# A change to a kernel

A Trainium2 kernel in raw Bass. Each change is traced through the code before it is run; then its result is given, and at the end why.

## The inputs

From the reference program:

~~~python
kernel_name = 'mk_conv_seq_d2_conv_nchw512_r2_78c13a'
~~~

The reference program's inputs, by name, type and shape:

~~~text
x: float32 [2, 256, 32, 32]
L0_conv_bn1_g: float32 [256]
L0_conv_bn1_b: float32 [256]
L0_conv_bn2_g: float32 [256]
L0_conv_bn2_b: float32 [256]
L0_conv_qw: float32 [8, 32, 32]
L0_conv_kw: float32 [8, 32, 32]
L0_conv_vw: float32 [8, 32, 32]
L0_conv_out_w: float32 [256, 256]
L0_conv_out_b: float32 [256]
L0_conv_off_dw_w: float32 [32, 1, 6, 6]
L0_conv_off_dw_b: float32 [32]
L0_conv_off_pw_w: float32 [2, 32]
L0_conv_cpb_w1: float32 [2, 64]
L0_conv_cpb_b1: float32 [64]
L0_conv_cpb_w2: float32 [64, 64]
L0_conv_cpb_b2: float32 [64]
L0_conv_cpb_w3: float32 [64, 1]
L0_conv_cpb_b3: float32 [1]
L0_conv_mlp_w1: float32 [1024, 256]
L0_conv_mlp_b1: float32 [1024]
L0_conv_mlp_w2: float32 [256, 1024]
L0_conv_mlp_b2: float32 [256]
L1_conv_W_qkv: float32 [256, 768]
L1_conv_b_qkv: float32 [768]
L1_conv_W_out: float32 [256, 256]
L1_conv_b_out: float32 [256]
~~~

## The kernel

This version passes the check below. Parts that the changes do not touch are left out, as marked.

~~~python
import concourse.bass as bass
from concourse import mybir
from contextlib import ExitStack
import numpy as np
P = 128
B, C, H, W = 2, 256, 32, 32
N = H * W
CT = C // P
T = B * CT
NH, D = 8, 32
G = B * NH
HP = P // D
KD = 8
J = KD * KD
FT = 4 * C // P
TAPS, STRIDE = 6, 4
PADW, PADR = W + 2, 36
CH = 64
HALF = N // 2
NK = N // P
BN_INV = 1.0 / float(np.sqrt(np.float32(1.0 + 1e-5)))
SCALE = D ** -0.5
CHUNKS, STEPS = 8, 64
PARTS_S = [0, 0, 1, 1, 0, 2]
PARTS_W = [0, 1, 0, 1, 2, 0]
NR = len(PARTS_S)
ROWS = 4 * NR + 3
RING = 4
AHEAD2 = 3
AHEAD1 = AHEAD2 + RING
LOG_MAX = 1.5
Q_STACK = [[0, 0, 1, 1], [0, 2, 1, 2]]
K_STACK = [[0, 1, 0, 1], [2, 0, 2, 1]]
VEC = {}
# ... lines 35 to 40 left out
NVEC = _at
def build(nc, d, out):
    fp32, bf16, fp16, fp32r = mybir.dt.float32, mybir.dt.bfloat16, mybir.dt.float16, mybir.dt.float32r
    i32 = mybir.dt.int32
    ALU, ACT, AX = mybir.AluOpType, mybir.ActivationFunctionType, mybir.AxisListType
    ctx = ExitStack()
    with ctx:
        def sb(name, shape, dt=fp32):
            return ctx.enter_context(nc.sbuf_tensor(name, shape, dt))
        def sem(name):
            return ctx.enter_context(nc.semaphore(name))
        def dram(name, shape, dt):
            return nc.dram_tensor(name, shape, dt, kind="Internal").ap()
# ... lines 54 to 59 left out
        ident = sb("ident", [P, P])
        gridj = sb("gridj", [2 * G, J])
        gridq = sb("gridq", [2 * G, W])
        X = sb("X", [P, T, N])
        XN = sb("XN", [P, T, N])
# ... lines 65 to 84 left out
        w1r = sb("w1r", [3, CH])
        w1p = sb("w1p", [3, 3, CH], bf16)
        wl1 = sb("wl1", [P, P], bf16)
        w2bd = sb("w2bd", [P, P])
        w2T = sb("w2T", [P, P])
        w2h, w2l = sb("w2h", [P, P], fp32r), sb("w2l", [P, P], fp32r)
        w3s = sb("w3s", [P, 2], bf16)
        cs = sb("cs", [P, 12])
        sx = sb("sx", [P, G + 1, CHUNKS, W], bf16)
        sy = sb("sy", [P, G + 1, CHUNKS, W], bf16)
        SIM = sb("SIM", [P, G, NK * J])
        big = sb("big", [P, 12, N])
        kvs = sb("kvs", [P, T, J])
        ks = sb("ks", [P, T, J])
        vs = sb("vs", [J, T, P])
        mv = [sb(f"mv{i}", [P, N], bf16) for i in range(2)]
        gb = m1[:, :, :]
        hx = m2[:, 0:4, :].rearrange("p a b -> p (a b)")
        h1h, h1l = sb("h1h", [P, RING, HALF], fp32r), sb("h1l", [P, RING, HALF], fp32r)
        h2 = [big[:, i // 2, HALF * (i % 2):HALF * (i % 2 + 1)] for i in range(RING)]
        h2h = [big[:, 2, 256 * i:256 * (i + 1)].bitcast(fp16) for i in range(RING)]
        h2l = [big[:, 3, 256 * i:256 * (i + 1)].bitcast(fp16) for i in range(RING)]
        smax = sb("smax", [P, HP * NK])
        ssum = sb("ssum", [P, HP * NK])
        srec = sb("srec", [P, HP * NK])
        pos = SIM[0:2 * G, 0:4, :].rearrange("p a b -> p (a b)")
        pp = SIM[0:2 * G, 4:8, :].rearrange("p a b -> p (a b)")
        pn = SIM[0:2 * G, 8:12, :].rearrange("p a b -> p (a b)")
        s3 = SIM[0:2 * G, 12:16, :].rearrange("p a b -> p (a b)")
        xnT = big[:, 0:4, :]
        wsm = big[:, 4:12, :]
        att = [big[0:J, i, :] for i in (0, 1)]
        ao = big[:, 2:6, :]
        hm = big[:, 6:10, :].rearrange("p a b -> p (a b)").rearrange("p (f n) -> p f n", f=FT)
        spt = [gb[0:2 * G, 0, :].bitcast(bf16), gb[0:2 * G, 1, :].bitcast(bf16), m2[0:2 * G, 0:4, :].rearrange("p a b -> p (a b)").bitcast(bf16)]
        ps = ctx.enter_context(nc.psum_tensor("ps", [P, 8 * 512], fp32))
        def bank(i, n=1):
            return ps[:, 512 * i:512 * (i + n)]
        z1 = [bank(i) for i in (0, 1, 5, 6)]
        z2 = [bank(i) for i in (2, 3)]
        def v(name, i=0, n=1):
            a = VEC[name][0] + i
            return vec[:, a:a + n]
# ... lines 128 to 133 left out
        pwl_ready, pw_ready, off_ready, gxy_ready = (sem(x) for x in ("pwl_ready", "pw_ready", "off_ready", "gxy_ready"))
        grid_out, grid_in, w1p_ready, w1_out, w1_in = (sem(x) for x in ("grid_out", "grid_in", "w1p_ready", "w1_out", "w1_in"))
        pn_ready, ln_ready, sparts_ready, s_out, s_in = (sem(x) for x in ("pn_ready", "ln_ready", "sparts_ready", "s_out", "s_in"))
        ws_ready, kv_ready, kv_saved, k_ready, v_ready, k_saved, v_saved = (
            sem(x) for x in ("ws_ready", "kv_ready", "kv_saved", "k_ready", "v_ready", "k_saved", "v_saved"))
        abs_ready, hat_ready = sem("abs_ready"), sem("hat_ready")
        q_copied, qk_ready, qk_saved = sem("q_copied"), sem("qk_ready"), sem("qk_saved")
        mv_ready, z1_ready, h1h_ready, h1l_ready, z2_ready, h2_ready, h2h_ready = (
            sem(x) for x in ("mv_ready", "z1_ready", "h1h_ready", "h1l_ready", "z2_ready", "h2_ready", "h2h_ready"))
        h2l_pool, h2l_dve, bias_ready, bias_saved = (sem(x) for x in ("h2l_pool", "h2l_dve", "bias_ready", "bias_saved"))
        bound_in, bound_ready, w2s_ready, w2sT_ready, w2_ready = (
            sem(x) for x in ("bound_in", "bound_ready", "w2s_ready", "w2sT_ready", "w2_ready"))
        shifted, exped, normed, aT_ready, aT_saved, o_ready, o_saved = (
            sem(x) for x in ("shifted", "exped", "normed", "aT_ready", "aT_saved", "o_ready", "o_saved"))
# ... lines 148 to 158 left out
            sem(x) for x in ("rT_ready", "rT_saved", "fin_ready", "fin_saved", "stored"))
        V = big[:, 0:4, :].rearrange("p a b -> p (a b)").rearrange("p (j n d) -> p j n d", j=NK, n=G)
        RES = big[:, 4:8, :].rearrange("p a b -> p (a b)").rearrange("p (i n d) -> p i n d", i=NK, n=G)
        rT = XN
        PR = [big[:, 8, :], big[:, 9, :]]
        PTS = [big[:, 10, :], big[:, 11, :]]
        F = [SIM[:, 0:2, :].rearrange("p a b -> p (a b)"), SIM[:, 2:4, :].rearrange("p a b -> p (a b)")]
        R = [SIM[:, 4:6, :].rearrange("p a b -> p (a b)"), SIM[:, 6:8, :].rearrange("p a b -> p (a b)")]
        part = [[SIM[:, 8 + 3 * i + a, :].bitcast(bf16) for a in range(3)] for i in range(2)]
        QS = [[SIM[:, 4 * i + a, :].bitcast(bf16) for a in range(2)] for i in range(2)]
        KS = [[SIM[:, 4 * i + 2 + a, :].bitcast(bf16) for a in range(2)] for i in range(2)]
        amax = [sb(f"amax{i}", [P, 1]) for i in range(2)]
        aneg = [sb(f"aneg{i}", [P, 1]) for i in range(2)]
        asum = [sb(f"asum{i}", [P, 1]) for i in range(4)]
        arec = [sb(f"arec{i}", [P, 1]) for i in range(2)]
        out_v = out.rearrange("b (c p) n -> p b c n", p=P)
        x_v = d["x"].rearrange("b (c p) n -> p b c n", p=P)
        block = ctx.enter_context(nc.Block())
        @block.sync
        def _(sp):
            sp.dma_start(vec[:, :], d["vecs"]).then_inc(ld_vec, 16)
            for b in range(B):
                sp.dma_start(X[:, CT * b:CT * (b + 1), :], x_v[:, b]).then_inc(ld_x[b], 16)
            sp.dma_start(ident[:, :], d["ident"]).then_inc(ld_vec, 16)
            sp.dma_start(gridj[:, :], d["gridj"]).then_inc(ld_vec, 16)
            sp.dma_start(gridq[:, :], d["gridq"]).then_inc(ld_vec, 16)
            sp.wait_ge(cleared, 6)
            for w, src in ((qw, "qwT"), (kw, "kwT"), (vw, "vwT")):
                for h in range(HP):
                    sp.dma_start(w[D * h:D * (h + 1), :, D * h:D * (h + 1)],
                                 d[src].rearrange("(t h) c o -> h c t o", h=HP)[h]).then_inc(ld_bd, 16)
            for h in range(2):
                sp.dma_start(w2bd[CH * h:CH * (h + 1), CH * h:CH * (h + 1)], d["cw2"]).then_inc(ld_bd, 16)
# ... lines 192 to 195 left out
            for jh in range(2):
                for c in range(2):
                    for r in range(NR):
                        row = 2 * NR * jh + NR * c + r
                        sp.dma_start(wl1[row:row + 97:32, CH * jh:CH * (jh + 1)],
                                     w1_d[c, PARTS_W[r]:PARTS_W[r] + 1, :].to_broadcast((4, CH))).then_inc(w1_in, 16)
                for a in range(3):
                    sp.dma_start(wl1[4 * NR + a:4 * NR + a + 97:32, CH * jh:CH * (jh + 1)],
                                 w1_d[2, a:a + 1, :].to_broadcast((4, CH))).then_inc(w1_in, 16)
            sp.wait_ge(gxy_ready, 1)
            sp.dma_start(grid_d, gxy[:, :]).then_inc(grid_out, 16)
            sp.wait_ge(sparts_ready, 3)
            for a in range(3):
                sp.dma_start(s_d[a].rearrange("c g n -> (c g) n"), spt[a]).then_inc(s_out, 16)
            sp.wait_ge(s_out, 48)
            sp.wait_ge(cleared, 9 + G + 1)
            sv = s_d.rearrange("a c g (h q n) -> a c h q g n", h=2, q=4)
# ... lines 213 to 220 left out
            sp.dma_start(gb[:, :, :].rearrange("p a b -> p (a b)"),
                         grid_d.rearrange("a b -> (a b)").partition_broadcast(P)).then_inc(grid_in, 16)
            sp.wait_ge(ws_ready, NK)
            sp.wait_ge(q_copied, T)
            for dst, src, n in ((outw, "out_wT", CT), (m1, "m1T", CT), (m2, "m2T", FT), (wqkv, "wqkv", CT), (wout, "wout", CT)):
                sp.dma_start(dst[:, :, :], d[src].rearrange("(t p) n -> p t n", p=P)).then_inc(ld_late, 16)
            sp.dma_start(bv[:, :, :], d["bv"].partition_broadcast(P)).then_inc(ld_late, 16)
            for n in range(2 * T):
                which, t = n // T, n % T
                dst = (q_d, k_d)[which]
                for a, s in enumerate((f_hi, f_mid, f_lo)):
                    sp.wait_ge(s, n + 1)
                    sp.dma_start(dst[a, P * t:P * (t + 1), :], part[n % 2][a]).then_inc(parts_out[n % 2], 16)
            def load_head(i, n):
                for st in range(2):
                    for r in range(HP):
                        sp.dma_start(QS[i][st][D * r:D * (r + 1), :],
                                     q_d[Q_STACK[st][r], bass.ds(n * D, D), :]).then_inc(st_in[i], 16)
                        sp.dma_start(KS[i][st][D * r:D * (r + 1), :],
                                     k_d[K_STACK[st][r], bass.ds(n * D, D), :]).then_inc(st_in[i], 16)
# ... lines 241 to 256 left out
        def _(pool):
# ... lines 258 to 261 left out
            for g in range(G + 1):
                pool.tensor_copy(sx[:, g, :, :], v("one_rows").unsqueeze(2).to_broadcast((P, CHUNKS, W))).then_inc(cleared, 1)
            def spread(i, g, jj):
                shape = (P, H, W)
                pool.tensor_tensor(mv[i][:, :].rearrange("p (a b) -> p a b", a=H),
                                   sx[:, g, jj, :].unsqueeze(1).to_broadcast(shape),
                                   sy[:, g, jj, :].unsqueeze(2).to_broadcast(shape), ALU.add).then_inc(mv_ready, 1)
            pool.wait_ge(q_saved, 2 * T)
            pool.wait_ge(xT_ready, 2 * T)
            for t in range(T):
                row = PADR * t + 1
                pool.tensor_copy(XN[:, t, :].rearrange("p (a b) -> p a b", b=W), qpad[:, row:row + H, 1:1 + W]).then_inc(q_copied, 1)
            pool.wait_ge(s_in, 16 * 4 * NR)
            def low2(m):
                if m % RING != RING - 1:
                    pool.tensor_tensor(h2l[m % RING], h2[m % RING], h2h[m % RING], ALU.subtract).then_inc(h2l_pool, 1)
            spread(0, 0, 0)
            spread(1, 0, 1)
# ... lines 280 to 282 left out
            with pool.Fori(0, G) as g:
                for m in range(AHEAD2, STEPS + AHEAD2):
                    if m % RING != RING - 1:
                        pool.wait_ge(h2h_ready, STEPS * g + m + 1)
                        low2(m)
                    if m % 8 == 5:
                        c = m // 8 + 2
                        pool.wait_ge(z1_ready, STEPS * g + 8 * (c - 1))
                        spread(c % 2, g + c // CHUNKS, c % CHUNKS)
        @block.scalar
        def _(act):
# ... lines 294 to 299 left out
            for r in range(2 * T):
                act.wait_ge(xT_ready, r + 1)
                act.activation(xnT[:, r // 2, HALF * (r % 2):HALF * (r % 2 + 1)], bank(r), ACT.Identity).then_inc(xT_saved, 1)
            act.wait_ge(conv_ready, 1)
            act.activation(gel[:, :, :], conv[:, :, :], ACT.Gelu, bias=v("dw_b")).then_inc(gelu_ready, 1)
            act.wait_ge(pw_ready, 1)
            act.activation(off[:, :], ps[0:2 * G, 0:J], ACT.Tanh).then_inc(off_ready, 1)
            act.wait_ge(pn_ready, 1)
            act.activation(pp, pp, ACT.Ln, bias=1.0).then_inc(ln_ready, 1)
            act.wait_ge(pn_ready, 2)
            act.activation(pn, pn, ACT.Ln, bias=1.0).then_inc(ln_ready, 1)
            act.wait_ge(grid_in, 16)
            for i in range(NK + 1):
# ... lines 313 to 316 left out
            act.wait_ge(kv_ready, 1)
            act.activation(kvs[:, :, :], bank(1)[:, 0:T * J].rearrange("p (t j) -> p t j", t=T), ACT.Identity).then_inc(kv_saved, 1)
            act.wait_ge(k_ready, 1)
            act.activation(ks[:, :, :], bank(2)[:, 0:T * J].rearrange("p (t j) -> p t j", t=T), ACT.Identity,
                           scale=SCALE).then_inc(k_saved, 1)
            act.wait_ge(v_ready, 1)
            act.activation(vs[:, :, :], ps[0:J, 512 * 3:512 * 4].rearrange("p (t o) -> p t o", t=T), ACT.Identity).then_inc(v_saved, 1)
            act.wait_ge(s_out, 48)
            for g in range(G):
                act.wait_ge(qk_ready, g + 1)
                act.activation(SIM[:, g, :], bank(4 + g % 4), ACT.Identity).then_inc(qk_saved, 1)
            def high1(m):
                act.activation(h1h[:, m % RING, :], z1[m % RING], ACT.Relu).then_inc(h1h_ready, 1)
            def relu2(m):
                act.activation(h2[m % RING], z2[m % 2], ACT.Relu, bias=cs[:, 9:10]).then_inc(h2_ready, 1)
            for m in range(RING):
                act.wait_ge(z1_ready, m + 1)
# ... lines 334 to 340 left out
            with act.Fori(0, G) as g:
                for m in range(AHEAD2, STEPS + AHEAD2):
                    act.wait_ge(z2_ready, STEPS * g + m + 1)
                    relu2(m)
                    act.wait_ge(z1_ready, STEPS * g + m + RING + 1)
                    high1(m + RING)
            for t in range(T):
                act.wait_ge(shifted, t + 1)
                act.activation(SIM[:, HP * t:HP * (t + 1), :], SIM[:, HP * t:HP * (t + 1), :], ACT.Exp).then_inc(exped, 1)
            for g in range(G):
                act.wait_ge(aT_ready, g + 1)
                act.activation(att[g % 2], ps[0:J, 1024 * (g % 2):1024 * (g % 2) + N], ACT.Identity).then_inc(aT_saved, 1)
                if g % HP == HP - 1:
                    t = g // HP
                    act.wait_ge(o_ready, t + 1)
                    act.activation(ao[:, t, :], bank(4 + 2 * (t % 2), 2), ACT.Identity).then_inc(o_saved, 1)
            for n in range(T):
                for ct in range(CT):
                    b, hf = n // 2, n % 2
                    act.wait_ge(x1_ready, CT * n + ct + 1)
                    act.activation(XN[:, CT * b + ct, HALF * hf:HALF * (hf + 1)], X[:, CT * b + ct, HALF * hf:HALF * (hf + 1)],
                                   ACT.Identity, scale=sc[:, CT + ct:CT + ct + 1], bias=v("bn2_b", ct)).then_inc(xn2_ready, 1)
            for n in range(T):
                for f in range(FT):
                    act.wait_ge(hid_ready, FT * n + f + 1)
                    act.activation(hm[:, f, :], bank(f % 4), ACT.Gelu, bias=v("mlp_b1", f)).then_inc(hid_saved, 1)
            for n in range(2 * T):
# ... lines 368 to 370 left out
                if n >= 2:
                    act.wait_ge(f_lo, n - 1)
                    act.wait_ge(parts_out[i], 48 * (n // 2))
                act.activation(F[i], bank(2 * i, 2), ACT.Identity, bias=v(("bq", "bk")[which], t % CT)).then_inc(f_ready, 1)
                act.wait_ge(f_ready, n + 1)
                act.activation(part[i][0], F[i], ACT.Copy).then_inc(f_hi, 1)
                act.wait_ge(f_res, n + 1)
                act.activation(part[i][1], R[i], ACT.Copy).then_inc(f_mid, 1)
            with act.Fori(0, G // 2) as k:
                for u in range(16):
# ... lines 381 to 383 left out
                    act.wait_ge(pT_ready, 16 * k + u + 1)
                    act.activation(PTS[u % 2][:, 0:HALF], bank(4), ACT.Identity).then_inc(pTa_saved, 1)
            for n in range(2 * T):
                act.wait_ge(rT_ready, n + 1)
                act.activation(rT[:, n // 2, HALF * (n % 2):HALF * (n % 2 + 1)], bank(n % 4), ACT.Identity).then_inc(rT_saved, 1)
        @block.vector
        def _(dve):
            chain = [0]
            def link(ins):
                chain[0] += 1
                ins.then_inc(dve_chain, 1)
                dve.wait_ge(dve_chain, chain[0])
            dve.wait_ge(ld_vec, 64)
            dve.tensor_scalar(sc[:, 0:CT], v("bn1_g", 0, CT), BN_INV, None, ALU.mult).then_inc(scales_ready, 1)
            dve.tensor_scalar(sc[:, CT:2 * CT], v("bn2_g", 0, CT), BN_INV, None, ALU.mult)
            dve.wait_ge(ld_w1, 16)
            link(dve.tensor_copy(w1p[:, 0, :], w1s[:, :]))
            link(dve.tensor_tensor(w1r[:, :], w1s[:, :], w1p[:, 0, :], ALU.subtract))
            link(dve.tensor_copy(w1p[:, 1, :], w1r[:, :]))
            dve.tensor_tensor(w1p[:, 2, :], w1r[:, :], w1p[:, 1, :], ALU.subtract).then_inc(w1p_ready, 1)
            dve.wait_ge(ld_bd, 16 * (3 * HP + 4))
            link(dve.tensor_scalar(w2h[:, :], w2bd[:, :], -1.0, None, ALU.mult))
            link(dve.tensor_tensor(w2l[:, :], w2bd[:, :], w2h[:, :].bitcast(fp32), ALU.max))
# ... lines 407 to 428 left out
            link(dve.memset(w3s[:, :], 0.0))
            link(dve.tensor_scalar(cs[:, 10:11], v("cw3"), 0.0, None, ALU.is_gt))
            link(dve.tensor_scalar(cs[:, 11:12], v("cw3"), 0.0, None, ALU.is_lt))
            link(dve.tensor_tensor(cs[:, 10:11], cs[:, 10:11], cs[:, 11:12], ALU.subtract))
            for h in range(2):
                a, b = CH * h, CH * (h + 1)
                link(dve.scalar_tensor_tensor(w3s[a:b, h:h + 1], cs[a:b, 7:8], 2.0 ** -14, cs[a:b, 10:11], ALU.mult, ALU.mult))
            dve.wait_ge(w2sT_ready, 1)
            link(dve.tensor_copy(w2h[:, :], bank(0)[:, 0:P]))
            dve.tensor_tensor(w2l[:, :], bank(0)[:, 0:P], w2h[:, :].bitcast(fp32), ALU.subtract).then_inc(w2_ready, 1)
            dve.wait_ge(cleared, 8)
            for h in range(HP):
                for t in range(T):
# ... lines 442 to 465 left out
            link(dve.tensor_tensor(pos.rearrange(r3, j=J), gridq[:, :].unsqueeze(1).to_broadcast(shape),
                                   npos[:, :].unsqueeze(2).to_broadcast(shape), ALU.subtract))
            dve.tensor_scalar(pp, pos, 0.0, None, ALU.max).then_inc(pn_ready, 1)
            dve.tensor_scalar(pn, pos, -1.0, 0.0, ALU.mult, ALU.max).then_inc(pn_ready, 1)
            dve.wait_ge(ln_ready, 2)
            link(dve.tensor_tensor(s3, pp, pn, ALU.subtract))
            link(dve.tensor_copy(spt[0], s3))
            link(dve.tensor_tensor(pos, s3, spt[0], ALU.subtract))
            link(dve.tensor_copy(spt[1], pos))
            dve.tensor_tensor(spt[2], pos, spt[1], ALU.subtract).then_inc(sparts_ready, 3)
            dve.wait_ge(hat_ready, 1)
            for k in range(NK):
                dve.wait_ge(hat_ready, k + 2)
                dve.tensor_tensor(wsm[:, k, :], wsm[:, k, :], hx[:, :], ALU.mult).then_inc(ws_ready, 1)
            def low1(m):
                dve.scalar_tensor_tensor(h1l[:, m % RING, :], z1[m % RING], 0.0, h1h[:, m % RING, :].bitcast(fp32),
                                         ALU.max, ALU.subtract).then_inc(h1l_ready, 1)
            def high2(m):
                dve.tensor_copy(h2h[m % RING], h2[m % RING]).then_inc(h2h_ready, 1)
            dve.wait_ge(qk_saved, G)
            dve.sem_inc(bias_saved, 1)
            for m in range(RING):
                dve.wait_ge(h1h_ready, m + 1)
                low1(m)
            for m in range(AHEAD2):
                dve.wait_ge(h2_ready, m + 1)
                high2(m)
                dve.wait_ge(h1h_ready, m + RING + 1)
                low1(m + RING)
            with dve.Fori(0, G) as g:
                for m in range(AHEAD2, STEPS + AHEAD2):
                    dve.wait_ge(h2_ready, STEPS * g + m + 1)
                    high2(m)
                    dve.wait_ge(h1h_ready, STEPS * g + m + RING + 1)
                    low1(m + RING)
                    if m % RING == RING - 1:
                        dve.wait_ge(h2h_ready, STEPS * g + m + 1)
                        dve.tensor_tensor(h2l[m % RING], h2[m % RING], h2h[m % RING], ALU.subtract).then_inc(h2l_dve, 1)
                dve.wait_ge(bias_ready, g + 1)
                dve.tensor_tensor(SIM[:, g, :], bank(4), SIM[:, g, :], ALU.add).then_inc(bias_saved, 1)
            dve.wait_ge(bias_saved, G + 1)
            for t in range(T):
                s = SIM[:, HP * t:HP * (t + 1), :].rearrange("p g (i j) -> p (g i) j", j=J)
                shape = (P, HP * NK, J)
                link(dve.tensor_reduce(smax[:, :], s, AX.X, ALU.max))
                link(dve.tensor_scalar(smax[:, :], smax[:, :], v("cb3"), None, ALU.add))
                dve.scalar_tensor_tensor(s, s, v("cb3"), smax[:, :].unsqueeze(2).to_broadcast(shape),
                                         ALU.add, ALU.subtract).then_inc(shifted, 1)
                dve.wait_ge(exped, t + 1)
                link(dve.tensor_reduce(ssum[:, :], s, AX.X, ALU.add))
                link(dve.reciprocal(srec[:, :], ssum[:, :]))
                dve.tensor_tensor(s, s, srec[:, :].unsqueeze(2).to_broadcast(shape), ALU.mult).then_inc(normed, 1)
            for n in range(T):
                b, hf = n // 2, n % 2
                for ct in range(CT):
                    r = CT * n + ct
                    xs = X[:, CT * b + ct, HALF * hf:HALF * (hf + 1)]
                    dve.wait_ge(y_ready, r + 1)
                    dve.scalar_tensor_tensor(xs, bank(r % 4), v("out_b", ct), xs, ALU.add, ALU.add).then_inc(x1_ready, 1)
            for n in range(T):
                b, hf = n // 2, n % 2
                for ct in range(CT):
# ... lines 528 to 530 left out
                    dve.wait_ge(xn2_ready, r + 1)
                    dve.scalar_tensor_tensor(xs, bank(4 + r % 4), v("mlp_b2", ct), xs, ALU.add, ALU.add).then_inc(x2_ready, 1)
            for n in range(2 * NK):
                b, jt = n // NK, n % NK
                dve.wait_ge(vv_ready, n + 1)
                dve.tensor_tensor(V[:, jt, NH * b:NH * (b + 1), :], bank(4 + n % 4)[:, 0:C].rearrange("p (n d) -> p n d", d=D),
                                  bv[:, :, :], ALU.add).then_inc(vv_saved, 1)
            for n in range(2 * T):
                i = n % 2
                dve.wait_ge(f_hi, n + 1)
                dve.tensor_tensor(R[i], F[i], part[i][0], ALU.subtract).then_inc(f_res, 1)
                dve.wait_ge(f_mid, n + 1)
                dve.tensor_tensor(part[i][2], R[i], part[i][1], ALU.subtract).then_inc(f_lo, 1)
            dve.sem_inc(oo_saved, 1)
            with dve.Fori(0, G // 2) as k:
                def move(u):
                    dve.wait_ge(pT_ready, 16 * k + u + 1)
                    dve.tensor_copy(PTS[u % 2][:, HALF:N], bank(5)).then_inc(pTd_saved, 1)
                def norm(u):
                    dve.wait_ge(oo_ready, 16 * k + u + 1)
                    dve.reciprocal(arec[u % 2][:, :], asum[u % 4][:, :]).then_inc(rec_done, 1)
                    dve.wait_ge(rec_done, 16 * k + u + 1)
                    dve.tensor_scalar(RES[:, u % NK, 2 * k + u // NK, :], bank(6 + u % 2)[:, 0:D], arec[u % 2][:, :], None,
                                      ALU.mult).then_inc(oo_saved, 1)
                for u in range(16):
                    dve.wait_ge(sc_ready, 16 * k + u + 1)
                    dve.tensor_reduce(amax[u % 2][:, :], bank(2 * (u % 2), 2), AX.X, ALU.max).then_inc(max_done, 1)
                    dve.wait_ge(max_done, 16 * k + u + 1)
                    dve.tensor_scalar(aneg[u % 2][:, :], amax[u % 2][:, :], -SCALE, None, ALU.mult).then_inc(mx_ready, 1)
                    if u >= 1:
                        move(u - 1)
# ... lines 562 to 566 left out
            for n in range(2 * T):
                b, ct, hf = n // 4, n // 2 % 2, n % 2
                xs = X[:, CT * b + ct, HALF * hf:HALF * (hf + 1)]
                dve.wait_ge(fin_ready, n + 1)
                dve.scalar_tensor_tensor(xs, bank(4 + n % 4), v("b_out", ct), xs, ALU.add, ALU.add).then_inc(fin_saved, 1)
        @block.tensor
        def _(pe):
            pe.wait_ge(bound_in, 1)
            pe.matmul(bank(0)[:, 0:1], w2l[:, :].bitcast(fp32), cs[:, 4:5], start=True, stop=True).then_inc(bound_ready, 1)
            pe.wait_ge(w2s_ready, 1)
            pe.wait_ge(ld_vec, 64)
            pe.transpose(bank(0)[:, 0:P], w2T[:, :], ident[:, :]).then_inc(w2sT_ready, 1)
            pe.wait_ge(w2_ready, 1)
            for t in range(T):
                pe.wait_ge(xn_ready, t + 1)
                for hf in range(2):
                    pe.matmul(bank(2 * t + hf), qw[:, t % CT, :], XN[:, t, HALF * hf:HALF * (hf + 1)],
                              start=True, stop=True).then_inc(q_ready, 1)
            pe.wait_ge(ld_vec, 64)
            for r in range(2 * T):
# ... lines 587 to 608 left out
            for t in range(T):
                last = pe.matmul(bank(2)[:, J * t:J * (t + 1)], kw[:, t % CT, :], kvs[:, t, :], start=True, stop=True)
            last.then_inc(k_ready, 1)
            for t in range(T):
                last = pe.matmul(ps[0:J, 512 * 3 + P * t:512 * 3 + P * (t + 1)], kvs[:, t, :], vw[:, t % CT, :], start=True, stop=True)
            last.then_inc(v_ready, 1)
            pe.wait_ge(k_saved, 1)
            pe.wait_ge(q_copied, T)
            for g in range(G):
                t, h = g // HP, g % HP
                if g >= 4:
                    pe.wait_ge(qk_saved, g - 3)
                for i in range(NK):
                    last = pe.matmul(bank(4 + g % 4)[:, J * i:J * (i + 1)], XN[D * h:D * (h + 1), t, P * i:P * (i + 1)],
                                     ks[D * h:D * (h + 1), t, :], start=True, stop=True)
                last.then_inc(qk_ready, 1)
            def layer1(m, g):
                c, q, hf = m // 8, m % 8 // 2, m % 2
                if m % 8 == 0:
                    pe.wait_ge(mv_ready, CHUNKS * g + c + 1)
                pe.matmul(z1[m % RING], wl1[32 * q:32 * q + ROWS, :], mv[c % 2][32 * q:32 * q + ROWS, HALF * hf:HALF * (hf + 1)],
                          start=True, stop=True).then_inc(z1_ready, 1)
            def layer2(m, g):
                pe.wait_ge(h1l_ready, STEPS * g + m + 1)
                pe.matmul(z2[m % 2], w2h[:, :], h1h[:, m % RING, :], start=True, stop=False)
                pe.matmul(z2[m % 2], w2h[:, :], h1l[:, m % RING, :], start=False, stop=False)
                pe.matmul(z2[m % 2], w2l[:, :], h1h[:, m % RING, :], start=False, stop=True).then_inc(z2_ready, 1)
            def layer3(m, g):
                c, q, hf = m // 8, m % 8 // 2, m % 2
                if m % RING == RING - 1:
                    pe.wait_ge(h2l_dve, STEPS // RING * g + (m + 1) // RING)
                else:
                    pe.wait_ge(h2l_pool, (STEPS - STEPS // RING) * g + m + 1 - (m + 1) // RING)
                for i in range(4):
                    a = J * (4 * hf + i) + 8 * q + c
                    pe.matmul(bank(4)[:, a:a + 33:32], h2h[m % RING][:, P * i:P * (i + 1)], w3s[:, :], start=True, stop=False)
                    last = pe.matmul(bank(4)[:, a:a + 33:32], h2l[m % RING][:, P * i:P * (i + 1)], w3s[:, :], start=False, stop=True)
                return last
            pe.wait_ge(w1_in, 16 * (4 * NR + 6))
            pe.wait_ge(qk_saved, G)
            for m in range(RING):
                layer1(m, 0)
            for m in range(AHEAD2):
                if m >= 2:
                    pe.wait_ge(h2_ready, m - 1)
                layer2(m, 0)
                layer1(m + RING, 0)
            with pe.Fori(0, G) as g:
                for i in range(STEPS):
                    pe.wait_ge(h2_ready, STEPS * g + i + AHEAD2 - 1)
                    layer2(i + AHEAD2, g)
                    layer1(i + AHEAD1, g)
                    if i == 0:
                        pe.wait_ge(bias_saved, g + 1)
                    last = layer3(i, g)
                last.then_inc(bias_ready, 1)
            for g in range(G):
                t, h = g // HP, g % HP
                pe.wait_ge(normed, t + 1)
                if g == 0:
                    pe.wait_ge(h1l_ready, STEPS * G + AHEAD1)
                    pe.wait_ge(h2_ready, STEPS * G + AHEAD2)
                    pe.wait_ge(h2l_pool, (STEPS - STEPS // RING) * G + AHEAD2)
                if g >= 2:
                    pe.wait_ge(aT_saved, g - 1)
                for i in range(NK):
                    last = pe.transpose(ps[0:J, 1024 * (g % 2) + P * i:1024 * (g % 2) + P * (i + 1)],
                                        SIM[:, g, J * i:J * (i + 1)], ident[:, :])
                last.then_inc(aT_ready, 1)
                pe.wait_ge(aT_saved, g + 1)
                if h == 0 and t >= 2:
                    pe.wait_ge(o_saved, t - 1)
                for hf in range(2):
                    a = 512 * (4 + 2 * (t % 2) + hf)
                    last = pe.matmul(ps[D * h:D * (h + 1), a:a + HALF], vs[:, t, D * h:D * (h + 1)],
                                     att[g % 2][:, HALF * hf:HALF * (hf + 1)], start=True, stop=True)
                if h == HP - 1:
                    last.then_inc(o_ready, 1)
            pe.wait_ge(ld_late, 16 * 6)
            pe.wait_ge(o_saved, T)
            for n in range(T):
                b, hf = n // 2, n % 2
# ... lines 691 to 739 left out
            def scores(u):
                i, it = u // NK, u % NK
                for jh in range(2):
                    for st in range(2):
                        last = pe.matmul(bank(2 * (u % 2) + jh), QS[i][st][:, P * it:P * (it + 1)],
                                         KS[i][st][:, HALF * jh:HALF * (jh + 1)], start=(st == 0), stop=(st == 1))
                last.then_inc(sc_ready, 1)
            def weigh(u, k):
                pe.wait_ge(pTa_saved, 16 * k + u + 1)
                pe.wait_ge(pTd_saved, 16 * k + u + 1)
                pe.wait_ge(oo_saved, 16 * k + max(u - 1, 0) + 1)
                for jt in range(NK):
                    last = pe.matmul(bank(6 + u % 2)[:, 0:D], PTS[u % 2][:, P * jt:P * (jt + 1)], V[:, jt, 2 * k + u // NK, :],
                                     start=(jt == 0), stop=(jt == NK - 1))
                last.then_inc(oo_ready, 1)
# ... lines 755 to 793 left out
def kernel(**inputs):
# ... lines 795 to 800 left out
    def col(x):
        return x.reshape(-1, P).T
    def rep(x, n):
        return _np.tile(x, (n, 1))
    bqkv = a[L1 + "b_qkv"].reshape(NH, 3, D)
    part = _np.arange(P)
# ... lines 807 to 818 left out
    arrays = {
        "x": a["x"].reshape(B, C, N), "vecs": vecs, "ident": _np.eye(P, dtype=_np.float32),
        "gridj": _np.concatenate([_np.tile(j % KD, (G, 1)), _np.tile(j // KD, (G, 1))]).astype(_np.float32),
        "gridq": _np.tile(gq, (2 * G, 1)),
# ... lines 823 to 829 left out
    d = {k: nc.dram_tensor("in_" + k, v.shape, _mybir.dt.from_np(v.dtype), kind="ExternalInput").ap() for k, v in arrays.items()}
    out = nc.dram_tensor("out", (B, C, N), _mybir.dt.float32, kind="ExternalOutput").ap()
# ... lines 832 to 835 left out
~~~

## The check

Each version is built for the chip and then run in the instruction-level simulator with its race detector on. The run must end, and the outputs must be finite and agree with the reference within bounds. A version can fail by a data race, a semaphore race, a deadlock, NaN or inf, wrong values, a read of memory that it has not written, or a refusal by the build. The simulator fills memory that was never written with NaN and refuses most reads of bytes that still belong to an earlier tile.

## Change 1, to the kernel above

~~~diff
--- before.py
+++ after.py
@@ -88,11 +88,11 @@
         w2bd = sb("w2bd", [P, P])
         w2T = sb("w2T", [P, P])
         w2h, w2l = sb("w2h", [P, P], fp32r), sb("w2l", [P, P], fp32r)
-        w3s = sb("w3s", [P, 2], bf16)
+        w3s = sb("w3s", [P, 2 * P], bf16)
         cs = sb("cs", [P, 12])
         sx = sb("sx", [P, G + 1, CHUNKS, W], bf16)
         sy = sb("sy", [P, G + 1, CHUNKS, W], bf16)
-        SIM = sb("SIM", [P, G, NK * J])
+        BT = sb("BT", [P, G, HALF])
         big = sb("big", [P, 12, N])
         kvs = sb("kvs", [P, T, J])
         ks = sb("ks", [P, T, J])
@@ -104,16 +104,15 @@
         h2 = [big[:, i // 2, HALF * (i % 2):HALF * (i % 2 + 1)] for i in range(RING)]
         h2h = [big[:, 2, 256 * i:256 * (i + 1)].bitcast(fp16) for i in range(RING)]
         h2l = [big[:, 3, 256 * i:256 * (i + 1)].bitcast(fp16) for i in range(RING)]
-        smax = sb("smax", [P, HP * NK])
-        ssum = sb("ssum", [P, HP * NK])
-        srec = sb("srec", [P, HP * NK])
-        pos = SIM[0:2 * G, 0:4, :].rearrange("p a b -> p (a b)")
-        pp = SIM[0:2 * G, 4:8, :].rearrange("p a b -> p (a b)")
-        pn = SIM[0:2 * G, 8:12, :].rearrange("p a b -> p (a b)")
-        s3 = SIM[0:2 * G, 12:16, :].rearrange("p a b -> p (a b)")
+        smax, ssum, srec = ([sb(f"{n}{i}", [P, NK]) for i in range(2)] for n in ("smax", "ssum", "srec"))
+        pos = BT[0:2 * G, 0:4, :].rearrange("p a b -> p (a b)")
+        pp = BT[0:2 * G, 4:8, :].rearrange("p a b -> p (a b)")
+        pn = BT[0:2 * G, 8:12, :].rearrange("p a b -> p (a b)")
+        s3 = BT[0:2 * G, 12:16, :].rearrange("p a b -> p (a b)")
         xnT = big[:, 0:4, :]
         wsm = big[:, 4:12, :]
         att = [big[0:J, i, :] for i in (0, 1)]
+        prob = [big[:, 10 + i // 2, HALF * (i % 2):HALF * (i % 2 + 1)] for i in range(4)]
         ao = big[:, 2:6, :]
         hm = big[:, 6:10, :].rearrange("p a b -> p (a b)").rearrange("p (f n) -> p f n", f=FT)
         spt = [gb[0:2 * G, 0, :].bitcast(bf16), gb[0:2 * G, 1, :].bitcast(bf16), m2[0:2 * G, 0:4, :].rearrange("p a b -> p (a b)").bitcast(bf16)]
@@ -162,11 +161,11 @@
         rT = XN
         PR = [big[:, 8, :], big[:, 9, :]]
         PTS = [big[:, 10, :], big[:, 11, :]]
-        F = [SIM[:, 0:2, :].rearrange("p a b -> p (a b)"), SIM[:, 2:4, :].rearrange("p a b -> p (a b)")]
-        R = [SIM[:, 4:6, :].rearrange("p a b -> p (a b)"), SIM[:, 6:8, :].rearrange("p a b -> p (a b)")]
-        part = [[SIM[:, 8 + 3 * i + a, :].bitcast(bf16) for a in range(3)] for i in range(2)]
-        QS = [[SIM[:, 4 * i + a, :].bitcast(bf16) for a in range(2)] for i in range(2)]
-        KS = [[SIM[:, 4 * i + 2 + a, :].bitcast(bf16) for a in range(2)] for i in range(2)]
+        F = [BT[:, 0:2, :].rearrange("p a b -> p (a b)"), BT[:, 2:4, :].rearrange("p a b -> p (a b)")]
+        R = [BT[:, 4:6, :].rearrange("p a b -> p (a b)"), BT[:, 6:8, :].rearrange("p a b -> p (a b)")]
+        part = [[BT[:, 8 + 3 * i + a, :].bitcast(bf16) for a in range(3)] for i in range(2)]
+        QS = [[BT[:, 4 * i + a, :].bitcast(bf16) for a in range(2)] for i in range(2)]
+        KS = [[BT[:, 4 * i + 2 + a, :].bitcast(bf16) for a in range(2)] for i in range(2)]
         amax = [sb(f"amax{i}", [P, 1]) for i in range(2)]
         aneg = [sb(f"aneg{i}", [P, 1]) for i in range(2)]
         asum = [sb(f"asum{i}", [P, 1]) for i in range(4)]
@@ -321,10 +320,6 @@
                            scale=SCALE).then_inc(k_saved, 1)
             act.wait_ge(v_ready, 1)
             act.activation(vs[:, :, :], ps[0:J, 512 * 3:512 * 4].rearrange("p (t o) -> p t o", t=T), ACT.Identity).then_inc(v_saved, 1)
-            act.wait_ge(s_out, 48)
-            for g in range(G):
-                act.wait_ge(qk_ready, g + 1)
-                act.activation(SIM[:, g, :], bank(4 + g % 4), ACT.Identity).then_inc(qk_saved, 1)
             def high1(m):
                 act.activation(h1h[:, m % RING, :], z1[m % RING], ACT.Relu).then_inc(h1h_ready, 1)
             def relu2(m):
@@ -344,16 +339,18 @@
                     relu2(m)
                     act.wait_ge(z1_ready, STEPS * g + m + RING + 1)
                     high1(m + RING)
-            for t in range(T):
-                act.wait_ge(shifted, t + 1)
-                act.activation(SIM[:, HP * t:HP * (t + 1), :], SIM[:, HP * t:HP * (t + 1), :], ACT.Exp).then_inc(exped, 1)
-            for g in range(G):
-                act.wait_ge(aT_ready, g + 1)
-                act.activation(att[g % 2], ps[0:J, 1024 * (g % 2):1024 * (g % 2) + N], ACT.Identity).then_inc(aT_saved, 1)
-                if g % HP == HP - 1:
-                    t = g // HP
-                    act.wait_ge(o_ready, t + 1)
-                    act.activation(ao[:, t, :], bank(4 + 2 * (t % 2), 2), ACT.Identity).then_inc(o_saved, 1)
+            for g in range(G + 2):
+                if g < G:
+                    act.wait_ge(shifted, g + 1)
+                    act.activation(prob[g % 4], prob[g % 4], ACT.Exp).then_inc(exped, 1)
+                if g >= 2:
+                    e = g - 2
+                    act.wait_ge(aT_ready, e + 1)
+                    act.activation(att[e % 2], ps[0:J, 1024:1024 + N], ACT.Identity).then_inc(aT_saved, 1)
+                    if e % HP == HP - 1:
+                        t = e // HP
+                        act.wait_ge(o_ready, t + 1)
+                        act.activation(ao[:, t, :], bank(4 + 2 * (t % 2), 2), ACT.Identity).then_inc(o_saved, 1)
             for n in range(T):
                 for ct in range(CT):
                     b, hf = n // 2, n % 2
@@ -432,7 +429,7 @@
             link(dve.tensor_tensor(cs[:, 10:11], cs[:, 10:11], cs[:, 11:12], ALU.subtract))
             for h in range(2):
                 a, b = CH * h, CH * (h + 1)
-                link(dve.scalar_tensor_tensor(w3s[a:b, h:h + 1], cs[a:b, 7:8], 2.0 ** -14, cs[a:b, 10:11], ALU.mult, ALU.mult))
+                link(dve.scalar_tensor_tensor(w3s[a:b, P - 1 + 32 * h:P + 32 * h], cs[a:b, 7:8], 2.0 ** -14, cs[a:b, 10:11], ALU.mult, ALU.mult))
             dve.wait_ge(w2sT_ready, 1)
             link(dve.tensor_copy(w2h[:, :], bank(0)[:, 0:P]))
             dve.tensor_tensor(w2l[:, :], bank(0)[:, 0:P], w2h[:, :].bitcast(fp32), ALU.subtract).then_inc(w2_ready, 1)
@@ -482,7 +479,7 @@
                                          ALU.max, ALU.subtract).then_inc(h1l_ready, 1)
             def high2(m):
                 dve.tensor_copy(h2h[m % RING], h2[m % RING]).then_inc(h2h_ready, 1)
-            dve.wait_ge(qk_saved, G)
+            dve.wait_ge(s_out, 48)
             dve.sem_inc(bias_saved, 1)
             for m in range(RING):
                 dve.wait_ge(h1h_ready, m + 1)
@@ -502,19 +499,27 @@
                         dve.wait_ge(h2h_ready, STEPS * g + m + 1)
                         dve.tensor_tensor(h2l[m % RING], h2[m % RING], h2h[m % RING], ALU.subtract).then_inc(h2l_dve, 1)
                 dve.wait_ge(bias_ready, g + 1)
-                dve.tensor_tensor(SIM[:, g, :], bank(4), SIM[:, g, :], ALU.add).then_inc(bias_saved, 1)
+                dve.tensor_copy(BT[:, g, :], bank(4)).then_inc(bias_saved, 1)
             dve.wait_ge(bias_saved, G + 1)
-            for t in range(T):
-                s = SIM[:, HP * t:HP * (t + 1), :].rearrange("p g (i j) -> p (g i) j", j=J)
-                shape = (P, HP * NK, J)
-                link(dve.tensor_reduce(smax[:, :], s, AX.X, ALU.max))
-                link(dve.tensor_scalar(smax[:, :], smax[:, :], v("cb3"), None, ALU.add))
-                dve.scalar_tensor_tensor(s, s, v("cb3"), smax[:, :].unsqueeze(2).to_broadcast(shape),
-                                         ALU.add, ALU.subtract).then_inc(shifted, 1)
-                dve.wait_ge(exped, t + 1)
-                link(dve.tensor_reduce(ssum[:, :], s, AX.X, ALU.add))
-                link(dve.reciprocal(srec[:, :], ssum[:, :]))
-                dve.tensor_tensor(s, s, srec[:, :].unsqueeze(2).to_broadcast(shape), ALU.mult).then_inc(normed, 1)
+            shape = (P, NK, J)
+            def normalise(e):
+                pr = prob[e % 4].rearrange("p (i j) -> p i j", j=J)
+                dve.wait_ge(exped, e + 1)
+                link(dve.tensor_reduce(ssum[e % 2][:, :], pr, AX.X, ALU.add))
+                link(dve.reciprocal(srec[e % 2][:, :], ssum[e % 2][:, :]))
+                dve.tensor_tensor(pr, pr, srec[e % 2][:, :].unsqueeze(2).to_broadcast(shape), ALU.mult).then_inc(normed, 1)
+            for g in range(G):
+                sim = bank(g % 2).rearrange("p (i j) -> p i j", j=J)
+                dve.wait_ge(qk_ready, g + 1)
+                link(dve.tensor_reduce(smax[g % 2][:, :], sim, AX.X, ALU.max))
+                link(dve.tensor_scalar(smax[g % 2][:, :], smax[g % 2][:, :], v("cb3"), None, ALU.add))
+                if g >= 4:
+                    dve.wait_ge(aT_ready, g - 3)
+                dve.scalar_tensor_tensor(prob[g % 4].rearrange("p (i j) -> p i j", j=J), sim, v("cb3"),
+                                         smax[g % 2][:, :].unsqueeze(2).to_broadcast(shape), ALU.add, ALU.subtract).then_inc(shifted, 1)
+                if g >= 1:
+                    normalise(g - 1)
+            normalise(G - 1)
             for n in range(T):
                 b, hf = n // 2, n % 2
                 for ct in range(CT):
@@ -612,16 +617,6 @@
             for t in range(T):
                 last = pe.matmul(ps[0:J, 512 * 3 + P * t:512 * 3 + P * (t + 1)], kvs[:, t, :], vw[:, t % CT, :], start=True, stop=True)
             last.then_inc(v_ready, 1)
-            pe.wait_ge(k_saved, 1)
-            pe.wait_ge(q_copied, T)
-            for g in range(G):
-                t, h = g // HP, g % HP
-                if g >= 4:
-                    pe.wait_ge(qk_saved, g - 3)
-                for i in range(NK):
-                    last = pe.matmul(bank(4 + g % 4)[:, J * i:J * (i + 1)], XN[D * h:D * (h + 1), t, P * i:P * (i + 1)],
-                                     ks[D * h:D * (h + 1), t, :], start=True, stop=True)
-                last.then_inc(qk_ready, 1)
             def layer1(m, g):
                 c, q, hf = m // 8, m % 8 // 2, m % 2
                 if m % 8 == 0:
@@ -639,13 +634,11 @@
                     pe.wait_ge(h2l_dve, STEPS // RING * g + (m + 1) // RING)
                 else:
                     pe.wait_ge(h2l_pool, (STEPS - STEPS // RING) * g + m + 1 - (m + 1) // RING)
-                for i in range(4):
-                    a = J * (4 * hf + i) + 8 * q + c
-                    pe.matmul(bank(4)[:, a:a + 33:32], h2h[m % RING][:, P * i:P * (i + 1)], w3s[:, :], start=True, stop=False)
-                    last = pe.matmul(bank(4)[:, a:a + 33:32], h2l[m % RING][:, P * i:P * (i + 1)], w3s[:, :], start=False, stop=True)
-                return last
+                a = P - 1 - (J * hf + 8 * q + c)
+                pe.matmul(bank(4), w3s[:, a:a + P], h2h[m % RING], start=(m == 0), stop=False)
+                return pe.matmul(bank(4), w3s[:, a:a + P], h2l[m % RING], start=False, stop=(m == STEPS - 1))
             pe.wait_ge(w1_in, 16 * (4 * NR + 6))
-            pe.wait_ge(qk_saved, G)
+            pe.wait_ge(v_ready, 1)
             for m in range(RING):
                 layer1(m, 0)
             for m in range(AHEAD2):
@@ -662,18 +655,31 @@
                         pe.wait_ge(bias_saved, g + 1)
                     last = layer3(i, g)
                 last.then_inc(bias_ready, 1)
+            def sims(g):
+                t, h = g // HP, g % HP
+                if g >= 2:
+                    pe.wait_ge(shifted, g - 1)
+                for i in range(NK):
+                    o = bank(g % 2)[:, J * i:J * (i + 1)]
+                    a = J * (i // 4)
+                    pe.matmul(o, BT[a:a + J, g, P * (i % 4):P * (i % 4 + 1)], ident[a:a + J, a:a + J], start=True, stop=False)
+                    last = pe.matmul(o, XN[D * h:D * (h + 1), t, P * i:P * (i + 1)], ks[D * h:D * (h + 1), t, :],
+                                     start=False, stop=True)
+                last.then_inc(qk_ready, 1)
+            pe.wait_ge(h1l_ready, STEPS * G + AHEAD1)
+            pe.wait_ge(h2_ready, STEPS * G + AHEAD2)
+            pe.wait_ge(h2l_pool, (STEPS - STEPS // RING) * G + AHEAD2)
+            pe.wait_ge(bias_saved, G + 1)
+            pe.wait_ge(q_copied, T)
+            sims(0)
+            sims(1)
             for g in range(G):
                 t, h = g // HP, g % HP
-                pe.wait_ge(normed, t + 1)
-                if g == 0:
-                    pe.wait_ge(h1l_ready, STEPS * G + AHEAD1)
-                    pe.wait_ge(h2_ready, STEPS * G + AHEAD2)
-                    pe.wait_ge(h2l_pool, (STEPS - STEPS // RING) * G + AHEAD2)
-                if g >= 2:
-                    pe.wait_ge(aT_saved, g - 1)
+                if g + 2 < G:
+                    sims(g + 2)
+                pe.wait_ge(normed, g + 1)
                 for i in range(NK):
-                    last = pe.transpose(ps[0:J, 1024 * (g % 2) + P * i:1024 * (g % 2) + P * (i + 1)],
-                                        SIM[:, g, J * i:J * (i + 1)], ident[:, :])
+                    last = pe.transpose(ps[0:J, 1024 + P * i:1024 + P * (i + 1)], prob[g % 4][:, J * i:J * (i + 1)], ident[:, :])
                 last.then_inc(aT_ready, 1)
                 pe.wait_ge(aT_saved, g + 1)
                 if h == 0 and t >= 2:
~~~

### Trace

1. Hunks in order.
   - `w3s` goes from [P, 2] to [P, 256] bf16. `SIM` becomes `BT` [P, G, HALF], the same 512 floats per g.
   - `smax`, `ssum` and `srec` become pairs of [P, 8]. `pos`, `pp`, `pn`, `s3`, `F`, `R`, `part`, `QS` and `KS` are rebased on `BT`. `prob` is four 512-wide slots in `big` rows 10 and 11.
   - ACT: the QK evacuation (`s_out`, `qk_ready`, `qk_saved`) is gone. Exp runs per head and leads attention by two; `att` is read from banks 2 and 3.
   - DVE: the w3 column placement changes, `s_out` replaces `qk_saved`, the bias is copied rather than added, and softmax is per head on banks 0 and 1.
   - PE: the early QK is gone, layer3 is transposed, `v_ready` replaces `qk_saved`, `sims` is added, and the transposes use banks 2 and 3.

2. Window of `w3s`: is every slice inside the tensor and aimed correctly? `a = P - 1 - (J * hf + 8 * q + c)`. For m=0, a=127 and the window is 127..254. For m=63, c=7, q=3, hf=1, so a=127-95=32 and the window is 32..159. The nonzero columns are 127 (partitions 0..63) and 159 (64..127). They land at rows 64hf+8q+c and 32 more. At m=63 that is 95 and 127, both inside. At m=26, c=3, q=1, hf=0: rows 11 and 43. The old target columns were `8 * q + c` and +32, so j agrees. All 256 columns come from `memset(w3s[:, :], 0.0)`, which is linked.

3. Accumulation in bank 4. Only m=0's first matmul has start. It covers all 128 partitions and 512 columns, and the other 127 matmuls add, with zeros on unrelated rows. Layer2's starts go to banks 2 and 3 and layer1's to 0, 1, 5, 6, so no bit in bank 4 is cleared midway. The fp16/bf16 operand pair existed before with roles swapped. The moving width is 512, one bank.

4. Handover of bank 4. The initial `sem_inc(bias_saved, 1)` gives 1, so g=0 passes `wait_ge(bias_saved, 1)`. Copy g raises it to g+2, and trip g+1 waits for exactly g+2. The last copy gives 17, equal to G+1. The reader waits on `bias_ready`, attached to the last matmul.

5. Removed waits: what did they protect? The PE lost `k_saved`, `q_copied` and `qk_saved` before the MLP.
   - Bank 2 is read by ACT for `ks` and bank 3 for `vs`. `layer2(0)` writes bank 2 after `h1l_ready` 1, which needs `h1h_ready` 1 from `high1(0)`, queued on ACT behind both reads. The Trainium skill calls ScalarE strict FIFO. Bank 3 follows with `layer2(1)`.
   - Banks 0, 1, 5 and 6: the last earlier readers are the offset, kv and xT evacuations. The PE wait before the k matmuls is among lines left out. These matmuls read `kvs`, which ACT makes from bank 1 after the other evacuations.
   - `q_copied` returns before `sims(0)`. `ks` is covered by the `h1l_ready` wait through ACT's queue.

6. Does DVE write `BT[:, 0, :]` over live `pos` or `s3`? Their last reader is the `spt[2]` instruction, which raises `sparts_ready`. SP waits for 3 before the DMAs that raise `s_out`, and DVE waits for `s_out` 48, the sum of exactly three DMAs. ACT's Ln users are covered by `ln_ready` 2.

7. Banks at the phase change. `h1l_ready` is 4+3+1024=1031, equal to STEPS*G+AHEAD1, so every z1 read is over. `h2_ready` 1027 closes z2. `h2l_pool` is 3+48*16=771. `bias_saved` 17 closes bank 4 and publishes `BT`. Sims then use banks 0 and 1, transposes 2 and 3, outputs 4 to 7.

8. `sims` layout. For i=0: lhsT `BT[0:64, g, 0:128]`, rhs `ident[0:64, 0:64]`, out [128, 64]. For i=5: a=64, columns 128..255, `ident[64:128, 64:128]`. Position 128*5 is position 128 of half 1, stored in rows 64..127, which matches. Both operands start on the same partition. Each pair is start then add, consecutive in the same columns. A later start clears bits of the bank but not the data already finished.

9. Can the two matmuls of a pair collide, as they use different PE rows? The bias one uses rows 0..63 or 64..127; the QK one uses 32h..32h+31. For h=3, i=0 the rows are disjoint, with the same bank and quadrants and no wait. The skill warns that different row tiles may not access one bank at the same time; its measured collision is for row tiles of one tiling mode. Here a 64-row matmul always alternates with a 32-row one, including i=3 to i=4, where a QK matmul lies between the two 64-row tiles. The skill also says matmuls start and complete in program order. It does not say whether two modes overlap. This stays a residual risk rather than a shown fault.

10. Handshake by hand.
   - PE: sims 0, 1; at g=0 `sims(2)` waits `shifted` 1, then `normed` 1.
   - DVE: shift 0; shift 1, normalise 0 (`exped` 1); shift 2 needs `qk_ready` 3, already issued before the PE blocks.
   - ACT: exp 0, 1, 2, then `aT_ready` 1. The PE blocks on `aT_saved` 1, which needs exp 2, hence shift 2, hence `sims(2)`: available.
   - Middle, g=4: DVE waits `aT_ready` 1 before slot 0 is rewritten, which is transpose 0 complete. At e=3 ACT first does exp 5, needing `sims(5)`, issued at PE g=3 ahead of transpose 3. `o_ready` 1 follows.
   - Tail: `normalise(14)` at DVE g=15, `normalise(15)` after the loop; ACT trips 16 and 17 take e=14 and 15. No cycle appears.

11. Reuse. `sims(g)` waits `shifted` g-1, the read of head g-2 from the same bank. Transposes of g+1 follow the PE's own `aT_saved` g+1 wait, so the single pair of banks 2, 3 suffices. `att[e % 2]` is rewritten after transposes e, which sit behind the output matmuls of e-2. `smax[g % 2]` is next written two heads on, after `normalise(g)` waited `exped` g+1, which implies the shift finished.

12. `big` rows 10 and 11 held `wsm`, consumed by the kv matmuls long before. `ao` is rows 2..5 and `att` rows 0, 1, so `prob` is disjoint; `PTS` comes later. `XN` keeps q until ACT's `xn2`, which follows `x1_ready`, after every sims. The DVE shift has one PSUM input and SBUF output, legal. Exp is in place after `shifted`.

13. Names: any use of `SIM` or `qk_saved` in lines left out cannot be seen. SBUF growth is 508 bytes less 192, small.

14. Weighing: layout, counts, bank reuse and handshakes all close. The riskiest new access is the two-row-tile accumulation in banks 0 and 1, closed only by in-order matmul completion and alternating row sizes. If the check objects, a PSUM conflict there is the likeliest form. The forecast is a pass.

Verdict before the run: it passes the check (chance of passing: 73 in 100).

### Result

The version failed with a data race.

~~~text
PsumBankConflict: PSUM bank conflict (core 0): PE WRITE(ps) and the earlier PE WRITE(ps) both use PSUM bank 0, partitions 0-31, and nothing orders them: the earlier instruction is PE instruction #6349 and engine PE is only synchronized with PE instructions through #6342. PSUM collision: two Tensor Engine matmuls from different row tiles (stationary operands at SBUF partitions 0 and 64, tiling mode 64x128) write the same PSUM bank quadrant (partitions 0-127 and 0-127) without ordering. The PE array runs different row tiles of one tiling mode concurrently; on trn2 this is NRT error 1004 (PSUM_COLLISION) at 4 or more fp32 columns per matmul and silently wrong sums at 1-2 columns.
Prior Instruction I-3943 :  PE Matmult out=[dt.float32@ps_set+192:[[4096, 128], [1, 64]]] in=[dt.float32@ident_set:[[128, 64], [1, 64]], dt.float32@BT_set+384:[[8192, 64], [1, 128]]] start_tensor_calc=True stop_tensor_calc=False tile_size=(64, 128) tile_position=(0, 0) 
Current Instruction I-3945 :  PE Matmult out=[dt.float32@ps_set+256:[[4096, 128], [1, 64]]] in=[dt.float32@ident_set+8256:[[128, 64], [1, 64]], dt.float32@BT_set+524288:[[8192, 64], [1, 128]]] start_tensor_calc=True stop_tensor_calc=False tile_size=(64, 128) tile_position=(64, 0) 
~~~

## Trying a fix

Both writes are bias matmuls of `sims(0)`. The prior one has output offset 192 = 64*3, BT offset 384 = 128*3 and `tile_position=(0, 0)`: i=3, a=0. The current one has output 256 = 64*4, BT 524288 = 64*8192 and `tile_position=(64, 0)`: i=4, a=64. The added `BT[a:a + J, ...]` changes the row tile in bank 0. The QK matmul between them is no wait, so the alternation in step 9 orders nothing for the checker. The repair can supply an ordering or remove the row tiles. Reading all 128 rows of `BT` against columns a to a+63 of `ident` picks the same values from one full-height tile, so no semaphore is needed. Every call of `sims` uses this line; within one call the QK tile stays at 32*h.

~~~diff
--- before.py
+++ after.py
@@ -663,5 +663,5 @@
                     o = bank(g % 2)[:, J * i:J * (i + 1)]
                     a = J * (i // 4)
-                    pe.matmul(o, BT[a:a + J, g, P * (i % 4):P * (i % 4 + 1)], ident[a:a + J, a:a + J], start=True, stop=False)
+                    pe.matmul(o, BT[:, g, P * (i % 4):P * (i % 4 + 1)], ident[:, a:a + J], start=True, stop=False)
                     last = pe.matmul(o, XN[D * h:D * (h + 1), t, P * i:P * (i + 1)], ks[D * h:D * (h + 1), t, :],
                                      start=False, stop=True)
~~~

Every bias matmul now spans all 128 rows, so no two 64-row tiles meet in banks 0 and 1. The result is unchanged: `ident` column a+j keeps only BT row a+j, and layer3 and the copy fill all 128 rows with finite values. Output shape, waits and storage stay as they were. The remaining risks are a check on the 128-row and 32-row mix, and a fault beyond `sims(0)` that the first stop hid. A pass is likely. Chance of passing: 86 in 100.

The patched version passed the check.

The run confirms that full-height bias tiles clear the reported conflict and that the values agree; the patched version was not run on a chip. The patch cures the fault: one bias row tile remains, with no added wait. It gives up only the half-height operands, so 64 more rows of `BT` meet zeros of `ident` and must be finite. `layer1` also moves between row tiles, but `h1l_ready` separates its writes to each bank.

## Why change 1 failed

The Trainium skill's PSUM page gives the deciding rule: different row tiles must not write one PSUM bank at the same time, and software has to keep them apart. Disjoint columns do not help. Before the change, QK went to `bank(4 + g % 4)` with h equal to `g % 4`, so each bank met one QK row tile. Whether the 32-row matmul between separates the 64-row tiles on a chip was not run.

The trace in hindsight. Step 9 reached the place but wrongly left it as "a residual risk rather than a shown fault". It named "including i=3 to i=4, where a QK matmul lies between the two 64-row tiles" and took alternating tile sizes for protection.

Step 9 also leaned on matmuls starting and completing in program order. That order does not keep tiles apart in time: packed row tiles start about 4 ns apart and overlap. Step 14 repeated the mistake with "closed only by in-order matmul completion and alternating row sizes".

Writing out `a` for i=3 and i=4 beside `o = bank(g % 2)[:, J * i:J * (i + 1)]`, and searching for a wait between them, would have shown the pair.

The question in step 9 was aimed at the mixed-size pairs. The patched version still alternates a bias matmul, now of 128 rows, with a 32-row one in the same bank, and the check accepts it.

To carry over. When matmul operands are sliced to 32 or 64 rows at varying start partitions, list the row tile of each write to a PSUM bank quadrant, and for different tiles of one mode require a wait or an explicit drain between them, or give them one row tile or different banks. A matmul of another tile size in between is no such wait for the checker.
